# A change to a kernel

A Trainium2 kernel in Tile. Each change is traced through the code before it is run; then its result is given, and at the end why.

## The inputs

From the reference program:

~~~python
kernel_name = 'mk_adaln_ffn_d1_seqx_r2_2e9d1d'
~~~

The reference program's inputs, by name, type and shape:

~~~text
x: float32 [8, 512, 2048]
itok_B_0_23: int32 [8]
L0_cond_W: float32 [2048, 2048]
L0_cond_b: float32 [2048]
L0_cond_lora_As: float32 [32, 2048, 16]
L0_cond_lora_Bs: float32 [32, 16, 2048]
L0_ffn_route_w: float32 [8, 2048]
L0_ffn_A: float32 [8, 16, 2048]
L0_ffn_Bw: float32 [8, 2048, 16]
~~~

## The kernel

This version passes the check below.

~~~python
from contextlib import ExitStack
import concourse.bass as bass
import concourse.tile as tile
from concourse import mybir
from concourse.bass import ds, ts
from concourse.masks import make_identity
from concourse._compat import with_exitstack
F32 = mybir.dt.float32
I32 = mybir.dt.int32
ALU = mybir.AluOpType
AX = mybir.AxisListType
COND_SCALING = 2.0
@with_exitstack
def kernel_body(
    ctx: ExitStack,
    tc: tile.TileContext,
    x: bass.AP,
    itok: bass.AP,
    w: bass.AP,
    bias: bass.AP,
    cond_a: bass.AP,
    cond_b: bass.AP,
    proj: bass.AP,
    ffn_b: bass.AP,
    out: bass.AP,
):
    nc = tc.nc
    P = 128
    Q = 32
    NQ = P // Q
    B, T, D = x.shape
    DO = w.shape[0]
    NP = proj.shape[1]
    ER = ffn_b.shape[0]
    E = NP - ER
    R = ER // E
    NJ = D // P
    NO = DO // P
    DQ = D // NQ
    TPB = T // P
    NT = B * TPB
    TPU = 2
    NU = NT // TPU
    XB = 5
    HJ = NJ // 2
    HN = D // 512 // 2
    NA = NP + R
    assert B * R == P and ER == P and DO == D and B == 2 * NQ
    const = ctx.enter_context(tc.tile_pool(name="const", bufs=1))
    xpool = ctx.enter_context(tc.tile_pool(name="xpool", bufs=1))
    qpool = ctx.enter_context(tc.tile_pool(name="qpool", bufs=2))
    tpool = ctx.enter_context(tc.tile_pool(name="tpool", bufs=3))
    small = ctx.enter_context(tc.tile_pool(name="small", bufs=2))
    dram = ctx.enter_context(tc.tile_pool(name="dram", bufs=1, space=bass.MemoryType.DRAM))
    wctx = ctx.enter_context(ExitStack())
    wpool = wctx.enter_context(tc.tile_pool(name="wpool", bufs=1))
    ps_s = ctx.enter_context(tc.tile_pool(name="ps_s", bufs=2, space=bass.MemoryType.PSUM))
    ps_c = wctx.enter_context(tc.tile_pool(name="ps_c", bufs=1, space=bass.MemoryType.PSUM))
    ctx.enter_context(tc.manual_schedule())
    warm = const.tile([P, P], F32, name="warm")
    nc.vector.memset(warm, 1.0)
    warm_a = const.tile([P, 2], F32, name="warm_a")
    nc.vector.memset(warm_a[:, :1], 1.0)
    it_i = const.tile([P, B], I32, name="it_i")
    pj = wpool.tile([P, NO, NP], F32, name="pj")
    proj_v = proj.rearrange("(c p) e -> p c e", p=P)
    def load_pj(c0, c1, eng=nc.sync):
        eng.dma_start(out=pj[:, c0:c1, :], in_=proj_v[:, c0:c1, :])
    w_tiles = []
    def load_w(oc):
        wt = wpool.tile([P, D], F32, tag="w", bufs=4, name=f"w_{oc}")
        nc.sync.dma_start(out=wt, in_=w[ts(oc, P), :])
        w_tiles.append(wt)
    load_pj(0, 1, nc.scalar)
    load_w(0)
    load_w(1)
    load_pj(3, 5)
    load_w(2)
    load_pj(5, 8)
    load_w(3)
    x_tiles = {}
    xpools = {k: xpool for k in range(3)}
    def load_x(u):
        xt = xpools[u % XB].tile([P, TPU, D], F32, tag=f"x{u % XB}", name=f"x_{u}")
        for k in range(TPU):
            b, r = divmod(TPU * u + k, TPB)
            nc.sync.dma_start(out=xt[:, k, :], in_=x[b, ts(r, P), :])
        x_tiles[u] = xt
    ident = const.tile([P, P], F32, name="ident")
    make_identity(nc, ident)
    nc.scalar.copy(warm_a[:, 1:2], warm_a[:, :1])
    load_pj(1, 3, nc.scalar)
    nc.scalar.dma_start(out=it_i, in_=itok.to_broadcast([P, B]))
    pm = ps_s.tile([P, P], F32, tag="s", name="pm")
    for _ in range(14):
        nc.tensor.matmul(pm, warm, warm, start=True, stop=True)
    own_i = const.tile([P, B], I32, name="own_i")
    nc.gpsimd.iota(own_i, pattern=[[-R, B]], base=0, channel_multiplier=1)
    quad_i = const.tile([P, NQ, 2], I32, name="quad_i")
    nc.gpsimd.iota(
        quad_i, pattern=[[1 - 2 * R * NQ, NQ], [-R * NQ, 2]], base=0, channel_multiplier=NQ
    )
    rank_i = const.tile([P, E], I32, name="rank_i")
    nc.gpsimd.iota(rank_i, pattern=[[-1, E]], base=E, channel_multiplier=0)
    own = const.tile([P, B], F32, name="own")
    nc.vector.tensor_copy(own, own_i)
    ge0 = const.tile([P, B], F32, name="ge0")
    nc.vector.tensor_scalar(ge0, own, 0.0, None, ALU.is_ge)
    mask = const.tile([P, B], F32, name="mask")
    nc.vector.tensor_scalar(mask, own, float(R - 1), None, ALU.is_le)
    nc.vector.tensor_tensor(mask, mask, ge0, ALU.mult)
    rank = const.tile([P, E], F32, name="rank")
    nc.vector.tensor_copy(rank, rank_i)
    raw = qpool.tile([P, 2, D], F32, tag="q", name="raw")
    ad_b = raw[:, 0, :]
    ad_ar = raw[:, 1, :].rearrange("p (k d) -> p k d", k=NQ)
    fb = const.tile([P, D], F32, name="fb")
    bias_o = const.tile([P, NO], F32, name="bias_o")
    it_f = const.tile([P, B], F32, name="it_f")
    def load_adapters_b():
        nc.vector.tensor_scalar(it_f, it_i, float(R), None, ALU.mult)
        row_f = const.tile([P, B], F32, name="row_f")
        nc.vector.tensor_tensor(row_f, it_f, own, ALU.add)
        nc.vector.tensor_tensor(row_f, row_f, mask, ALU.mult)
        brow_f = const.tile([P, 1], F32, name="brow_f")
        nc.vector.tensor_reduce(brow_f, row_f, AX.X, ALU.add)
        brow_i = const.tile([P, 1], I32, name="brow_i")
        nc.vector.tensor_copy(brow_i, brow_f)
        nc.gpsimd.indirect_dma_start(
            out=ad_b,
            out_offset=None,
            in_=cond_b,
            in_offset=bass.IndirectOffsetOnAxis(ap=brow_i, axis=0),
        )
        nc.gpsimd.dma_start(out=bias_o, in_=bias)
    def load_adapters_a():
        quad = const.tile([P, B], F32, name="quad")
        nc.vector.tensor_copy(quad, quad_i.rearrange("p i h -> p (i h)"))
        nc.vector.tensor_tensor(quad, quad, mask, ALU.mult)
        base = const.tile([P, 1], F32, name="base")
        nc.vector.tensor_reduce(base, quad, AX.X, ALU.add)
        odd = const.tile([P, 1], F32, name="odd")
        nc.vector.tensor_reduce(
            odd, mask.rearrange("p (i h) -> p h i", h=2)[:, 1, :], AX.X, ALU.add
        )
        it_q = const.tile([P, NQ, 2], F32, name="it_q")
        nc.vector.tensor_scalar(
            it_q, it_f.rearrange("p (k h) -> p k h", h=2), float(NQ), None, ALU.mult
        )
        arow_f = const.tile([P, NQ], F32, name="arow_f")
        nc.vector.tensor_tensor(arow_f, it_q[:, :, 1], it_q[:, :, 0], ALU.subtract)
        nc.vector.tensor_scalar(arow_f, arow_f, odd, base, ALU.mult, ALU.add)
        nc.vector.tensor_tensor(arow_f, arow_f, it_q[:, :, 0], ALU.add)
        arow_i = const.tile([P, NQ], I32, name="arow_i")
        nc.vector.tensor_copy(arow_i, arow_f)
        for m in range(NQ):
            nc.gpsimd.indirect_dma_start(
                out=ad_ar[:, m, :],
                out_offset=None,
                in_=cond_a.rearrange("s (i d) -> (s i) d", i=NQ),
                in_offset=bass.IndirectOffsetOnAxis(ap=arow_i[:, m : m + 1], axis=0),
            )
    one = const.tile([P, NQ, Q], F32, name="one")
    own4 = const.tile([P, NQ], F32, name="own4")
    hls = []
    def fill_constants():
        nc.vector.memset(one, 0.0)
        nc.vector.memset(one[:, :, R : R + 1], 1.0)
        nc.vector.tensor_reduce(
            own4, mask.rearrange("p (g h) -> p g h", h=2), AX.X, ALU.add
        )
        for k in range(2):
            h = const.tile([P, NQ, Q], F32, name=f"hls_{k}")
            nc.vector.memset(h, 0.0)
            nc.vector.tensor_copy(h[:, :, R : R + 1], own4.unsqueeze(2))
            hls.append(h)
    JC = NJ * 3 // 4
    cms = [const.tile([P, n, NA + R], F32, name=f"cm_{n}") for n in (JC, NJ - JC)]
    def cm(j):
        return cms[j // JC][:, j % JC, :]
    def place_a(b, copy):
        for k, part in enumerate(cms):
            n = part.shape[1]
            copy(part[:, :, ds(b % 2 * NA, R)], ad_aT[:, ds(k * JC, n), ts(b, R)])
    ad_aT = const.tile([P, NJ, P], F32, name="ad_aT")
    ad_bT = tpool.tile([P, NJ, P], F32, tag="t", name="ad_bT")
    g4 = const.tile([P, B, NP], F32, name="g4")
    GRP = 512 // NP
    groups = [(j0, min(GRP, NJ - j0)) for j0 in range(0, NJ, GRP)]
    def turn(dst, src, h):
        nc.vector.transpose(
            dst[:, ts(h, HJ), :].rearrange("p j (g t) -> p g j t", t=Q),
            src.rearrange("p g (j a) -> p g j a", a=Q)[:, :, ts(h, HJ), :],
        )
    xq_tiles = {}
    moves = [(g, i) for i in range(NQ) for g in range(NQ)]
    def shuffle(u, ms, copy):
        if not ms:
            return
        if u not in xq_tiles:
            xq_tiles[u] = qpool.tile([P, TPU, NQ, DQ], F32, tag="q", name=f"xq_{u}")
        for g, i in ms:
            copy(xq_tiles[u][ts(i, Q), :, g, :], x_tiles[u][ts(g, Q), :, ts(i, DQ)])
    xT_tiles = {}
    def turn_x(t, h):
        if t >= NT:
            return
        if h == 0:
            xT_tiles[t] = tpool.tile([P, NJ, P], F32, tag="t", name=f"xT_{t}")
        u, k = divmod(t, TPU)
        turn(xT_tiles[t], xq_tiles[u][:, k], h)
    pcs = [
        ps_c.tile([P, GRP, NP], F32, name=f"pc_{j0}") for j0, n in groups
    ]
    wv_tiles = {}
    def chunk_w(oc):
        copies = (nc.scalar.copy, nc.vector.tensor_copy)
        wv = [
            wpool.tile([P, HJ, P], F32, tag=f"wv{h}", bufs=2, name=f"wv{h}_{oc}")
            for h in range(2)
        ]
        wr = w_tiles[oc].rearrange("p (i j a) -> p j i a", i=NQ, a=Q)
        for h in range(2):
            wv_tiles[oc, h] = wv[h]
            dst = wv[h].rearrange("p j (i a) -> p j i a", a=Q)
            n = HJ // 2 if oc == 0 else HJ
            for k in range(HJ // n):
                copy = copies[1 - k] if oc == 0 else copies[h]
                copy(dst[:, ts(k, n)], wr[:, ds(h * HJ + k * n, n)])
        if oc + 4 < NO:
            if oc in (0, 1):
                load_pj(8 + 4 * oc, 12 + 4 * oc)
            load_w(oc + 4)
    def fold_w(oc):
        for q, (pc, (j0, n)) in enumerate(zip(pcs, groups)):
            for k in range(n):
                h, j = divmod(j0 + k, HJ)
                nc.tensor.matmul(
                    pc[:, k, :],
                    wv_tiles[oc, h][:, j, :],
                    pj[:, oc, :],
                    start=(oc == 0 and k == 0),
                    stop=(oc == NO - 1),
                    skip_group_check=True,
                )
            if oc == NO - 1:
                copy = nc.scalar.copy if q % 2 == 0 else nc.vector.tensor_copy
                copy(cms[j0 // JC][:, ds(j0 % JC, n), R:NA], pc[:, :n, :])
    bp = wpool.tile([P, NP], F32, name="bp")
    def fold_bias(js):
        for j in js:
            if j == 0:
                nc.vector.tensor_scalar(bp, pj[:, 0, :], bias_o[:, :1], None, ALU.mult)
            else:
                nc.vector.scalar_tensor_tensor(
                    bp, pj[:, j, :], bias_o[:, j : j + 1], bp, ALU.mult, ALU.add
                )
    def turn_adapters(g):
        pt = ps_s.tile([P, 4, P], F32, tag="s", name=f"pbT_{g}")
        for k in range(4):
            nc.tensor.transpose(pt[:, k, :], ad_b[:, ts(4 * g + k, P)], ident)
        nc.scalar.copy(ad_bT[:, ts(g, 4), :], pt)
    g_sb = wpool.tile([P, NP], F32, name="g_sb")
    g_dram = dram.tile([P, NP], F32, name="g_dram")
    def project_bias():
        pb = ps_s.tile([P, NP], F32, tag="s", name="pb")
        nc.tensor.matmul(
            pb, one.rearrange("p i s -> p (i s)"), bp, start=True, stop=True
        )
        nc.vector.tensor_copy(g4, pb.unsqueeze(1).to_broadcast([P, B, NP]))
    def project_adapters():
        pg = ps_s.tile([P, NP], F32, tag="s", name="pg")
        for j in range(NO):
            nc.tensor.matmul(
                pg, ad_bT[:, j, :], pj[:, j, :], start=(j == 0), stop=(j == NO - 1)
            )
        nc.vector.tensor_scalar(g_sb, pg, COND_SCALING, None, ALU.mult)
        nc.sync.dma_start(out=g_dram, in_=g_sb)
        for i in range(NQ):
            nc.sync.dma_start(
                out=g4[ds(i * Q, R)], in_=g_dram.rearrange("(b r) e -> r b e", r=R)
            )
    chunk_w(0)
    for oc in range(NO):
        if oc + 1 < NO:
            chunk_w(oc + 1)
        fold_w(oc)
        if oc == 2:
            fill_constants()
        if oc == 4:
            load_adapters_b()
        if oc == 7:
            load_adapters_a()
        if 8 <= oc < 12:
            turn_adapters(oc - 8)
        if oc in (9, 10):
            fold_bias(range(8 * (oc - 9), 8 * (oc - 8)))
        if oc == 8:
            load_x(0)
            shuffle(0, moves[6:], nc.gpsimd.tensor_copy)
        if oc == 11:
            nc.sync.dma_start(out=fb, in_=ffn_b)
            load_x(1)
            load_x(2)
            project_bias()
        if oc in (10, 11):
            turn(ad_aT, ad_ar, oc - 10)
        if oc == 11:
            for b in range(2):
                place_a(b, nc.vector.tensor_copy)
        if oc == 12:
            project_adapters()
        if oc in (12, 13, 14):
            shuffle(0, moves[2 * (oc - 12) : 2 * (oc - 11)], nc.scalar.copy)
        if oc == 14:
            for h in range(2):
                turn_x(0, h)
    wctx.close()
    ps_h = ctx.enter_context(tc.tile_pool(name="ps_h", bufs=2, space=bass.MemoryType.PSUM))
    ps_o = ctx.enter_context(tc.tile_pool(name="ps_o", bufs=2, space=bass.MemoryType.PSUM))
    xpool2 = ctx.enter_context(tc.tile_pool(name="xpool2", bufs=1))
    xpools.update({k: xpool2 for k in range(3, XB)})
    ph_tiles = {}
    hT_tiles = {}
    wh_tiles = {}
    pw_tiles = {}
    whT_tiles = {}
    po_tiles = {}
    def batch_of(t):
        return t // TPB
    def heads(t, j0, j1):
        s = batch_of(t) % 2
        if j0 == 0:
            pool, tag = (ps_h, "h") if t else (ps_s, "s")
            ph_tiles[t] = pool.tile([P, 512], F32, tag=tag, name=f"ph_{t}")[:, :NA]
        for j in range(j0, j1):
            nc.tensor.matmul(
                ph_tiles[t],
                xT_tiles[t][:, j, :],
                cm(j)[:, ds(s * R, NA)],
                start=(j == 0),
                stop=(j == NJ - 1),
            )
    def turn_low(t):
        s = batch_of(t) % 2
        h = hls[t % 2]
        nc.vector.tensor_tensor(
            h[:, :, :R],
            ph_tiles[t][:, ds(s * NP, R)].unsqueeze(1).to_broadcast([P, NQ, R]),
            own4.unsqueeze(2).to_broadcast([P, NQ, R]),
            ALU.mult,
        )
        hT = small.tile([P, P], F32, tag="hT", name=f"hT_{t}")
        nc.vector.transpose(hT, h.rearrange("p g s -> p (g s)"))
        hT_tiles[t] = hT
    def add_low(t):
        b = batch_of(t)
        nc.tensor.matmul(
            ph_tiles[t][:, ds((1 - b % 2) * R, NP)],
            hT_tiles.pop(t),
            g4[:, b, :],
            start=False,
            stop=True,
            skip_group_check=True,
        )
    def route(t):
        s = batch_of(t) % 2
        ph = ph_tiles.pop(t)[:, ds((1 - s) * R, NP)]
        top = small.tile([P, 1], F32, tag="top", name=f"top_{t}")
        nc.vector.tensor_reduce(top, ph[:, ER:NP], AX.X, ALU.max)
        key = small.tile([P, E], F32, tag="key", name=f"key_{t}")
        nc.vector.scalar_tensor_tensor(key, ph[:, ER:NP], top, rank, ALU.is_equal, ALU.mult)
        win = small.tile([P, 1], F32, tag="win", name=f"win_{t}")
        nc.vector.tensor_reduce(win, key, AX.X, ALU.max)
        rw = small.tile([P, E], F32, tag="rw", name=f"rw_{t}")
        nc.vector.tensor_scalar(rw, rank, win, top, ALU.is_equal, ALU.mult)
        wh = small.tile([P, ER], F32, tag="wh", name=f"wh_{t}")
        nc.vector.tensor_tensor(
            wh.rearrange("p (e r) -> p e r", r=R),
            ph[:, :ER].rearrange("p (e r) -> p e r", r=R),
            rw.unsqueeze(2).to_broadcast([P, E, R]),
            ALU.mult,
        )
        wh_tiles[t] = wh
    def turn_heads(t):
        pw = ps_s.tile([P, P], F32, tag="s", name=f"pw_{t}")
        nc.tensor.transpose(pw, wh_tiles.pop(t), ident)
        pw_tiles[t] = pw
    def keep_heads(t):
        whT_tiles[t] = small.tile([P, P], F32, tag="whT", name=f"whT_{t}")
        nc.scalar.copy(whT_tiles[t], pw_tiles.pop(t))
    def bank(tag, n):
        pool, shape = {
            "h": (ps_h, [P, 512]), "s": (ps_s, [P, 512]), "o": (ps_o, [P, HN, 512])
        }[tag]
        b = pool.tile(shape, F32, tag=tag, name=f"pe_{tag}")
        return n, (b[:, 0, :] if tag == "o" else b)[:, :n]
    ends = {
        (NT - 2, 0): (("o", 512), ("o", 512)),
        (NT - 2, 1): (("h", 512), ("s", 512)),
        (NT - 1, 0): (("h", 512), ("o", 512)),
        (NT - 1, 1): (("o", 512), ("h", 256), ("s", 256)),
    }
    def delta(t, h, within=None):
        c0 = h * D // 2
        if (t, h) in ends:
            cuts = ends[t, h]
        else:
            po = ps_o.tile([P, HN, 512], F32, tag="o", name=f"po_{t}_{h}")
            cuts = [(512, po[:, k, :]) for k in range(HN)]
            po_tiles[t, h] = [(ds(c0, D // 2), po.rearrange("p n d -> p (n d)"))]
        c = c0
        for cut in cuts:
            if (t, h) in ends:
                cut = bank(*cut)
                po_tiles.setdefault((t, h), []).append((ds(c, cut[0]), cut[1]))
            n, part = cut
            nc.tensor.matmul(part, whT_tiles[t], fb[:, ds(c, n)], start=True, stop=True)
            c += n
            if within:
                within()
                within = None
    def add_delta(t, h, n=None):
        u, k = divmod(t, TPU)
        pieces = po_tiles[t, h]
        po_tiles[t, h] = pieces[n:] if n else []
        for m, (cols, part) in enumerate(pieces[:n]):
            xs = x_tiles[u][:, k, cols]
            nc.vector.tensor_tensor(xs, xs, part, ALU.add)
            if (t, h) in ends:
                store(t, cols, nc.scalar if t == NT - 1 and m % 2 else nc.sync)
            elif h == 1:
                store(t, ds(0, D))
    def store(t, cols, eng=nc.sync):
        u, k = divmod(t, TPU)
        b, r = divmod(t, TPB)
        eng.dma_start(out=out[b, ts(r, P), cols], in_=x_tiles[u][:, k, cols])
    def piece(n):
        return divmod(n - 3, 2) if 0 <= n - 3 < 2 * NT else (-1, -1)
    def shuffle_slot(n):
        u, k = divmod(n + 6, 4)
        if 0 < u < NU:
            ms = moves[4 * k : 4 * k + 4]
            na = 3 if k == 2 else 2
            shuffle(u, ms[na:], nc.gpsimd.tensor_copy)
            return u, ms[:na]
        return u, ()
    for u in range(3, XB):
        load_x(u)
    for n in (-2, -1):
        shuffle(*shuffle_slot(n), nc.gpsimd.tensor_copy)
    for n in range(2 * NT + 4):
        t, h = divmod(n, 2)
        if t < NT:
            heads(t, h * HJ, h * HJ + HJ // 2)
            if n == 2:
                add_low(0)
            if n == 3:
                turn_heads(0)
            heads(t, h * HJ + HJ // 2, (h + 1) * HJ)
        if h == 0 and 0 < t <= NT:
            route(t - 1)
        tp, hp = piece(n - 1)
        if tp >= 0:
            add_delta(tp, hp)
        turn_x(t + 1, h)
        if h == 1 and 0 < t <= NT:
            keep_heads(t - 1)
        u, ms = shuffle_slot(n)
        shuffle(u, ms, nc.gpsimd.tensor_copy if n == 2 else nc.scalar.copy)
        if h == 1 and t < NT:
            turn_low(t)
        last = n in (2 * NT - 1, 2 * NT)
        if last:
            delta(*piece(n), (lambda: add_low(t)) if h else (lambda: turn_heads(t - 1)))
            if h == 1:
                add_delta(*piece(n), 1)
        elif piece(n)[0] >= 0:
            delta(*piece(n))
        if h == 1 and 0 < t < NT and not last:
            add_low(t)
        if h == 1 and t < NT:
            b, k = divmod(t, TPB)
            if k == 0 and 0 < b < B - 1:
                place_a(b + 1, nc.gpsimd.tensor_copy)
        if h == 0 and 1 < t <= NT and not last:
            turn_heads(t - 1)
        tq, hq = piece(n - 5)
        u, k = divmod(tq, TPU)
        if tq >= 0 and hq == 1 and k == TPU - 1 and u + XB < NU:
            load_x(u + XB)
def kernel(
    x,
    itok_B_0_23,
    L0_cond_W,
    L0_cond_b,
    L0_cond_lora_As,
    L0_cond_lora_Bs,
    L0_ffn_route_w,
    L0_ffn_A,
    L0_ffn_Bw,
):
    import numpy as np
    import concourse.bacc as bacc
    from concourse.bass_utils import run_bass_kernel_spmd
    slots, d, r = L0_cond_lora_As.shape
    e, do, _ = L0_ffn_Bw.shape
    laid = {
        "x": np.asarray(x),
        "itok": np.asarray(itok_B_0_23).reshape(1, -1),
        "w": np.asarray(L0_cond_W),
        "bias": np.asarray(L0_cond_b).reshape(-1, 128).T,
        "cond_a": np.asarray(L0_cond_lora_As).transpose(0, 2, 1).reshape(slots * r, d),
        "cond_b": np.asarray(L0_cond_lora_Bs).reshape(slots * r, -1),
        "proj": np.concatenate(
            [np.asarray(L0_ffn_A).reshape(e * r, -1), np.asarray(L0_ffn_route_w)]
        ).T,
        "ffn_b": np.asarray(L0_ffn_Bw).transpose(0, 2, 1).reshape(e * r, do),
    }
    nc = bacc.Bacc("TRN2", target_bir_lowering=False, num_devices=1)
    arrays, args = {}, []
    for name, a in laid.items():
        a = np.ascontiguousarray(a)
        arrays[f"in_{name}_dram"] = a
        args.append(
            nc.dram_tensor(
                f"in_{name}_dram", a.shape, mybir.dt.from_np(a.dtype), kind="ExternalInput"
            ).ap()
        )
    args.append(nc.dram_tensor("out_0_dram", x.shape, F32, kind="ExternalOutput").ap())
    with tile.TileContext(nc) as tc:
        kernel_body(tc, *args)
    res = run_bass_kernel_spmd(nc, [arrays], core_ids=[0])
    return res.results[0]["out_0_dram"]
~~~

## The check

Each version is built for the chip and then run in the instruction-level simulator with its race detector on. The run must end, and the outputs must be finite and agree with the reference within bounds. A version can fail by a data race, a semaphore race, a deadlock, NaN or inf, wrong values, a read of memory that it has not written, or a refusal by the build. The simulator fills memory that was never written with NaN and refuses most reads of bytes that still belong to an earlier tile. Tile gives a tile its slot at its first write; tiles of one tag take their slots in the order in which the code first writes them, while other ready work may be reordered; a deadlock over slots is found when the kernel is built.

## Change 1, to the kernel above

~~~diff
--- before.py
+++ after.py
@@ -44,14 +44,12 @@
     XB = 5
     HJ = NJ // 2
     HN = D // 512 // 2
-    NA = NP + R
     assert B * R == P and ER == P and DO == D and B == 2 * NQ
     const = ctx.enter_context(tc.tile_pool(name="const", bufs=1))
     xpool = ctx.enter_context(tc.tile_pool(name="xpool", bufs=1))
     qpool = ctx.enter_context(tc.tile_pool(name="qpool", bufs=2))
     tpool = ctx.enter_context(tc.tile_pool(name="tpool", bufs=3))
     small = ctx.enter_context(tc.tile_pool(name="small", bufs=2))
-    dram = ctx.enter_context(tc.tile_pool(name="dram", bufs=1, space=bass.MemoryType.DRAM))
     wctx = ctx.enter_context(ExitStack())
     wpool = wctx.enter_context(tc.tile_pool(name="wpool", bufs=1))
     ps_s = ctx.enter_context(tc.tile_pool(name="ps_s", bufs=2, space=bass.MemoryType.PSUM))
@@ -96,10 +94,6 @@
         nc.tensor.matmul(pm, warm, warm, start=True, stop=True)
     own_i = const.tile([P, B], I32, name="own_i")
     nc.gpsimd.iota(own_i, pattern=[[-R, B]], base=0, channel_multiplier=1)
-    quad_i = const.tile([P, NQ, 2], I32, name="quad_i")
-    nc.gpsimd.iota(
-        quad_i, pattern=[[1 - 2 * R * NQ, NQ], [-R * NQ, 2]], base=0, channel_multiplier=NQ
-    )
     rank_i = const.tile([P, E], I32, name="rank_i")
     nc.gpsimd.iota(rank_i, pattern=[[-1, E]], base=E, channel_multiplier=0)
     own = const.tile([P, B], F32, name="own")
@@ -113,16 +107,16 @@
     nc.vector.tensor_copy(rank, rank_i)
     raw = qpool.tile([P, 2, D], F32, tag="q", name="raw")
     ad_b = raw[:, 0, :]
-    ad_ar = raw[:, 1, :].rearrange("p (k d) -> p k d", k=NQ)
+    ad_ar = raw[:, 1, :]
     fb = const.tile([P, D], F32, name="fb")
     bias_o = const.tile([P, NO], F32, name="bias_o")
-    it_f = const.tile([P, B], F32, name="it_f")
+    brow_f = const.tile([P, 1], F32, name="brow_f")
     def load_adapters_b():
+        it_f = const.tile([P, B], F32, name="it_f")
         nc.vector.tensor_scalar(it_f, it_i, float(R), None, ALU.mult)
         row_f = const.tile([P, B], F32, name="row_f")
         nc.vector.tensor_tensor(row_f, it_f, own, ALU.add)
         nc.vector.tensor_tensor(row_f, row_f, mask, ALU.mult)
-        brow_f = const.tile([P, 1], F32, name="brow_f")
         nc.vector.tensor_reduce(brow_f, row_f, AX.X, ALU.add)
         brow_i = const.tile([P, 1], I32, name="brow_i")
         nc.vector.tensor_copy(brow_i, brow_f)
@@ -134,57 +128,32 @@
         )
         nc.gpsimd.dma_start(out=bias_o, in_=bias)
     def load_adapters_a():
-        quad = const.tile([P, B], F32, name="quad")
-        nc.vector.tensor_copy(quad, quad_i.rearrange("p i h -> p (i h)"))
-        nc.vector.tensor_tensor(quad, quad, mask, ALU.mult)
-        base = const.tile([P, 1], F32, name="base")
-        nc.vector.tensor_reduce(base, quad, AX.X, ALU.add)
-        odd = const.tile([P, 1], F32, name="odd")
+        arow_i = const.tile([P, 1], I32, name="arow_i")
+        nc.vector.tensor_copy(arow_i, brow_f)
+        nc.gpsimd.indirect_dma_start(
+            out=ad_ar,
+            out_offset=None,
+            in_=cond_a,
+            in_offset=bass.IndirectOffsetOnAxis(ap=arow_i, axis=0),
+        )
+    half = const.tile([P, 2], F32, name="half")
+    def fill_constants():
         nc.vector.tensor_reduce(
-            odd, mask.rearrange("p (i h) -> p h i", h=2)[:, 1, :], AX.X, ALU.add
-        )
-        it_q = const.tile([P, NQ, 2], F32, name="it_q")
-        nc.vector.tensor_scalar(
-            it_q, it_f.rearrange("p (k h) -> p k h", h=2), float(NQ), None, ALU.mult
-        )
-        arow_f = const.tile([P, NQ], F32, name="arow_f")
-        nc.vector.tensor_tensor(arow_f, it_q[:, :, 1], it_q[:, :, 0], ALU.subtract)
-        nc.vector.tensor_scalar(arow_f, arow_f, odd, base, ALU.mult, ALU.add)
-        nc.vector.tensor_tensor(arow_f, arow_f, it_q[:, :, 0], ALU.add)
-        arow_i = const.tile([P, NQ], I32, name="arow_i")
-        nc.vector.tensor_copy(arow_i, arow_f)
-        for m in range(NQ):
-            nc.gpsimd.indirect_dma_start(
-                out=ad_ar[:, m, :],
-                out_offset=None,
-                in_=cond_a.rearrange("s (i d) -> (s i) d", i=NQ),
-                in_offset=bass.IndirectOffsetOnAxis(ap=arow_i[:, m : m + 1], axis=0),
-            )
-    one = const.tile([P, NQ, Q], F32, name="one")
-    own4 = const.tile([P, NQ], F32, name="own4")
-    hls = []
-    def fill_constants():
-        nc.vector.memset(one, 0.0)
-        nc.vector.memset(one[:, :, R : R + 1], 1.0)
-        nc.vector.tensor_reduce(
-            own4, mask.rearrange("p (g h) -> p g h", h=2), AX.X, ALU.add
-        )
-        for k in range(2):
-            h = const.tile([P, NQ, Q], F32, name=f"hls_{k}")
-            nc.vector.memset(h, 0.0)
-            nc.vector.tensor_copy(h[:, :, R : R + 1], own4.unsqueeze(2))
-            hls.append(h)
+            half, mask.rearrange("p (k h) -> p h k", h=2), AX.X, ALU.add
+        )
     JC = NJ * 3 // 4
-    cms = [const.tile([P, n, NA + R], F32, name=f"cm_{n}") for n in (JC, NJ - JC)]
-    def cm(j):
-        return cms[j // JC][:, j % JC, :]
-    def place_a(b, copy):
-        for k, part in enumerate(cms):
-            n = part.shape[1]
-            copy(part[:, :, ds(b % 2 * NA, R)], ad_aT[:, ds(k * JC, n), ts(b, R)])
-    ad_aT = const.tile([P, NJ, P], F32, name="ad_aT")
+    parts = (JC, NJ - JC)
+    cs = [const.tile([P, n, NP], F32, name=f"c_{n}") for n in parts]
+    ms = {0: [const.tile([P, n, NP], F32, name=f"m0_{n}") for n in parts]}
+    ad_q = const.tile([P, NQ, 4, P], F32, name="ad_q")
+    def spread_a(q, k, copy):
+        src = ad_ar[ts(k, Q), :].rearrange("p (i j a) -> p j i a", i=NQ, a=Q)
+        dst = ad_q[ts(q, Q), k].rearrange("p j (i a) -> p j i a", a=Q)
+        copy(dst[:, :3], src[:, ds(3 * q, 3)])
+        copy(dst[:, 3:], src[:, ds(JC + q, 1)])
     ad_bT = tpool.tile([P, NJ, P], F32, tag="t", name="ad_bT")
     g4 = const.tile([P, B, NP], F32, name="g4")
+    c0b = const.tile([P, NP], F32, name="c0b")
     GRP = 512 // NP
     groups = [(j0, min(GRP, NJ - j0)) for j0 in range(0, NJ, GRP)]
     def turn(dst, src, h):
@@ -192,6 +161,11 @@
             dst[:, ts(h, HJ), :].rearrange("p j (g t) -> p g j t", t=Q),
             src.rearrange("p g (j a) -> p g j a", a=Q)[:, :, ts(h, HJ), :],
         )
+    eyes = const.tile([P, NQ, Q], F32, name="eyes")
+    nc.vector.tensor_reduce(
+        eyes[:, 0, :], ident.rearrange("p (q c) -> p c q", c=Q), AX.X, ALU.add
+    )
+    nc.vector.tensor_copy(eyes[:, 1:, :], eyes[:, :1, :].to_broadcast([P, NQ - 1, Q]))
     xq_tiles = {}
     moves = [(g, i) for i in range(NQ) for g in range(NQ)]
     def shuffle(u, ms, copy):
@@ -231,7 +205,7 @@
             if oc in (0, 1):
                 load_pj(8 + 4 * oc, 12 + 4 * oc)
             load_w(oc + 4)
-    def fold_w(oc):
+    def fold_w(oc, within=None):
         for q, (pc, (j0, n)) in enumerate(zip(pcs, groups)):
             for k in range(n):
                 h, j = divmod(j0 + k, HJ)
@@ -244,8 +218,12 @@
                     skip_group_check=True,
                 )
             if oc == NO - 1:
-                copy = nc.scalar.copy if q % 2 == 0 else nc.vector.tensor_copy
-                copy(cms[j0 // JC][:, ds(j0 % JC, n), R:NA], pc[:, :n, :])
+                k, jk = divmod(j0, JC)
+                c, m = (part[k][:, ds(jk, n), :] for part in (cs, ms[0]))
+                nc.scalar.copy(c, pc[:, :n, :])
+                nc.vector.tensor_tensor(m, m, c, ALU.add)
+            if q == 2 and within:
+                within()
     bp = wpool.tile([P, NP], F32, name="bp")
     def fold_bias(js):
         for j in js:
@@ -261,13 +239,10 @@
             nc.tensor.transpose(pt[:, k, :], ad_b[:, ts(4 * g + k, P)], ident)
         nc.scalar.copy(ad_bT[:, ts(g, 4), :], pt)
     g_sb = wpool.tile([P, NP], F32, name="g_sb")
-    g_dram = dram.tile([P, NP], F32, name="g_dram")
     def project_bias():
         pb = ps_s.tile([P, NP], F32, tag="s", name="pb")
-        nc.tensor.matmul(
-            pb, one.rearrange("p i s -> p (i s)"), bp, start=True, stop=True
-        )
-        nc.vector.tensor_copy(g4, pb.unsqueeze(1).to_broadcast([P, B, NP]))
+        nc.tensor.matmul(pb, warm, bp, start=True, stop=True)
+        nc.vector.tensor_copy(c0b, pb)
     def project_adapters():
         pg = ps_s.tile([P, NP], F32, tag="s", name="pg")
         for j in range(NO):
@@ -275,53 +250,99 @@
                 pg, ad_bT[:, j, :], pj[:, j, :], start=(j == 0), stop=(j == NO - 1)
             )
         nc.vector.tensor_scalar(g_sb, pg, COND_SCALING, None, ALU.mult)
-        nc.sync.dma_start(out=g_dram, in_=g_sb)
-        for i in range(NQ):
-            nc.sync.dma_start(
-                out=g4[ds(i * Q, R)], in_=g_dram.rearrange("(b r) e -> r b e", r=R)
+    def spread_g(ks):
+        for k in ks:
+            pq = ps_s.tile([P, NP], F32, tag="s", name=f"pq_{k}")
+            nc.tensor.matmul(
+                pq,
+                eyes[ts(k, Q)].rearrange("p q c -> p (q c)"),
+                g_sb[ts(k, Q), :],
+                start=True,
+                stop=True,
+                tile_position=(k * Q, 0),
             )
+            for h in range(2):
+                nc.vector.tensor_scalar(
+                    g4[:, 2 * k + h, :], pq, half[:, h : h + 1], None, ALU.mult
+                )
+    pieces = [(0, 3 * q, (q,) * 3) for q in range(NQ)] + [(1, 0, (0, 1)), (1, 2, (2, 3))]
+    def adapter_products(b, some, banks):
+        for n in range(3):
+            for z in some:
+                part, j0, qs = pieces[z]
+                if n < len(qs):
+                    q = qs[n]
+                    nc.tensor.matmul(
+                        banks[z][:, n, :],
+                        ad_q[ts(q, Q), b // 2, n if part == 0 else 3, :],
+                        g4[ts(q, Q), b, :],
+                        start=True,
+                        stop=True,
+                        tile_position=(q * Q, 0),
+                    )
+    def place(b, z):
+        part, j0, qs = pieces[z]
+        return part, ms[b % 2][part][:, ds(j0, len(qs)), :], cs[part][:, ds(j0, len(qs)), :]
+    def first_products(some):
+        banks = {
+            z: ps_s.tile([P, GRP, NP], F32, tag="s", name=f"pa_{z}") for z in some
+        }
+        adapter_products(0, some, banks)
+        for z in some:
+            _, m, _ = place(0, z)
+            nc.vector.tensor_copy(m, banks[z][:, : len(pieces[z][2]), :])
     chunk_w(0)
     for oc in range(NO):
         if oc + 1 < NO:
             chunk_w(oc + 1)
-        fold_w(oc)
+        fold_w(
+            oc,
+            {
+                13: lambda: spread_g((2, 3)),
+                14: lambda: first_products((2, 3)),
+            }.get(oc),
+        )
         if oc == 2:
             fill_constants()
         if oc == 4:
             load_adapters_b()
         if oc == 7:
             load_adapters_a()
-        if 8 <= oc < 12:
-            turn_adapters(oc - 8)
+        for g in {8: (0,), 9: (1, 2), 10: (3,)}.get(oc, ()):
+            turn_adapters(g)
         if oc in (9, 10):
             fold_bias(range(8 * (oc - 9), 8 * (oc - 8)))
         if oc == 8:
             load_x(0)
+            for k in range(NQ):
+                for q in range(3):
+                    spread_a(q, k, nc.gpsimd.tensor_copy)
             shuffle(0, moves[6:], nc.gpsimd.tensor_copy)
         if oc == 11:
+            for k in range(NQ):
+                spread_a(3, k, nc.scalar.copy)
             nc.sync.dma_start(out=fb, in_=ffn_b)
             load_x(1)
             load_x(2)
             project_bias()
-        if oc in (10, 11):
-            turn(ad_aT, ad_ar, oc - 10)
-        if oc == 11:
-            for b in range(2):
-                place_a(b, nc.vector.tensor_copy)
-        if oc == 12:
             project_adapters()
         if oc in (12, 13, 14):
             shuffle(0, moves[2 * (oc - 12) : 2 * (oc - 11)], nc.scalar.copy)
+        if oc == 12:
+            spread_g((0, 1))
+        if oc == 13:
+            first_products((0, 1))
         if oc == 14:
+            first_products((4, 5))
             for h in range(2):
                 turn_x(0, h)
     wctx.close()
     ps_h = ctx.enter_context(tc.tile_pool(name="ps_h", bufs=2, space=bass.MemoryType.PSUM))
     ps_o = ctx.enter_context(tc.tile_pool(name="ps_o", bufs=2, space=bass.MemoryType.PSUM))
     xpool2 = ctx.enter_context(tc.tile_pool(name="xpool2", bufs=1))
+    ms[1] = [xpool2.tile([P, n, NP], F32, name=f"m1_{n}") for n in parts]
     xpools.update({k: xpool2 for k in range(3, XB)})
     ph_tiles = {}
-    hT_tiles = {}
     wh_tiles = {}
     pw_tiles = {}
     whT_tiles = {}
@@ -329,47 +350,25 @@
     def batch_of(t):
         return t // TPB
     def heads(t, j0, j1):
-        s = batch_of(t) % 2
         if j0 == 0:
             pool, tag = (ps_h, "h") if t else (ps_s, "s")
-            ph_tiles[t] = pool.tile([P, 512], F32, tag=tag, name=f"ph_{t}")[:, :NA]
+            ph_tiles[t] = pool.tile([P, 512], F32, tag=tag, name=f"ph_{t}")[:, :NP]
+        m = ms[batch_of(t) % 2]
         for j in range(j0, j1):
             nc.tensor.matmul(
                 ph_tiles[t],
                 xT_tiles[t][:, j, :],
-                cm(j)[:, ds(s * R, NA)],
+                m[j // JC][:, j % JC, :],
                 start=(j == 0),
                 stop=(j == NJ - 1),
             )
-    def turn_low(t):
-        s = batch_of(t) % 2
-        h = hls[t % 2]
-        nc.vector.tensor_tensor(
-            h[:, :, :R],
-            ph_tiles[t][:, ds(s * NP, R)].unsqueeze(1).to_broadcast([P, NQ, R]),
-            own4.unsqueeze(2).to_broadcast([P, NQ, R]),
-            ALU.mult,
-        )
-        hT = small.tile([P, P], F32, tag="hT", name=f"hT_{t}")
-        nc.vector.transpose(hT, h.rearrange("p g s -> p (g s)"))
-        hT_tiles[t] = hT
-    def add_low(t):
-        b = batch_of(t)
-        nc.tensor.matmul(
-            ph_tiles[t][:, ds((1 - b % 2) * R, NP)],
-            hT_tiles.pop(t),
-            g4[:, b, :],
-            start=False,
-            stop=True,
-            skip_group_check=True,
-        )
     def route(t):
-        s = batch_of(t) % 2
-        ph = ph_tiles.pop(t)[:, ds((1 - s) * R, NP)]
+        hl = small.tile([P, NP], F32, tag="hl", name=f"hl_{t}")
+        nc.vector.tensor_tensor(hl, ph_tiles.pop(t), c0b, ALU.add)
         top = small.tile([P, 1], F32, tag="top", name=f"top_{t}")
-        nc.vector.tensor_reduce(top, ph[:, ER:NP], AX.X, ALU.max)
+        nc.vector.tensor_reduce(top, hl[:, ER:NP], AX.X, ALU.max)
         key = small.tile([P, E], F32, tag="key", name=f"key_{t}")
-        nc.vector.scalar_tensor_tensor(key, ph[:, ER:NP], top, rank, ALU.is_equal, ALU.mult)
+        nc.vector.scalar_tensor_tensor(key, hl[:, ER:NP], top, rank, ALU.is_equal, ALU.mult)
         win = small.tile([P, 1], F32, tag="win", name=f"win_{t}")
         nc.vector.tensor_reduce(win, key, AX.X, ALU.max)
         rw = small.tile([P, E], F32, tag="rw", name=f"rw_{t}")
@@ -377,11 +376,31 @@
         wh = small.tile([P, ER], F32, tag="wh", name=f"wh_{t}")
         nc.vector.tensor_tensor(
             wh.rearrange("p (e r) -> p e r", r=R),
-            ph[:, :ER].rearrange("p (e r) -> p e r", r=R),
+            hl[:, :ER].rearrange("p (e r) -> p e r", r=R),
             rw.unsqueeze(2).to_broadcast([P, E, R]),
             ALU.mult,
         )
         wh_tiles[t] = wh
+    def fold_adapter(b):
+        banks = {}
+        for z in range(0, 4, 2):
+            po = ps_o.tile([P, HN, 512], F32, tag="o", name=f"pa_{b}_{z}")
+            for k in range(2):
+                banks[z + k] = po[:, k, : GRP * NP].rearrange("p (j e) -> p j e", e=NP)
+        for z in (4, 5):
+            banks[z] = ps_s.tile([P, GRP, NP], F32, tag="s", name=f"pa_{b}_{z}")
+        adapter_products(b, range(4), banks)
+        adapter_products(b, (4, 5), banks)
+        for z in range(6):
+            part, m, c = place(b, z)
+            pa = banks[z][:, : len(pieces[z][2]), :]
+            if z < 2:
+                nc.vector.tensor_tensor(m, c, pa, ALU.add)
+            else:
+                nc.scalar.copy(m, pa)
+        for z in range(2, 6):
+            part, m, c = place(b, z)
+            nc.gpsimd.tensor_tensor(m, m, c, ALU.add)
     def turn_heads(t):
         pw = ps_s.tile([P, P], F32, tag="s", name=f"pw_{t}")
         nc.tensor.transpose(pw, wh_tiles.pop(t), ident)
@@ -449,41 +468,40 @@
         load_x(u)
     for n in (-2, -1):
         shuffle(*shuffle_slot(n), nc.gpsimd.tensor_copy)
+    def folds(n):
+        t, h = divmod(n, 2)
+        b, k = divmod(t, TPB)
+        return b + 1 if h == 1 and k == 2 and 0 <= b < B - 1 else None
     for n in range(2 * NT + 4):
         t, h = divmod(n, 2)
         if t < NT:
             heads(t, h * HJ, h * HJ + HJ // 2)
-            if n == 2:
-                add_low(0)
             if n == 3:
                 turn_heads(0)
             heads(t, h * HJ + HJ // 2, (h + 1) * HJ)
-        if h == 0 and 0 < t <= NT:
-            route(t - 1)
         tp, hp = piece(n - 1)
-        if tp >= 0:
+        if tp >= 0 and not folds(n - 1):
             add_delta(tp, hp)
         turn_x(t + 1, h)
+        if h == 1 and t < NT:
+            route(t)
         if h == 1 and 0 < t <= NT:
             keep_heads(t - 1)
-        u, ms = shuffle_slot(n)
-        shuffle(u, ms, nc.gpsimd.tensor_copy if n == 2 else nc.scalar.copy)
-        if h == 1 and t < NT:
-            turn_low(t)
-        last = n in (2 * NT - 1, 2 * NT)
-        if last:
-            delta(*piece(n), (lambda: add_low(t)) if h else (lambda: turn_heads(t - 1)))
-            if h == 1:
+        u, ms_u = shuffle_slot(n)
+        shuffle(u, ms_u, nc.gpsimd.tensor_copy if n == 2 else nc.scalar.copy)
+        if folds(n):
+            fold_adapter(folds(n))
+        elif n == 2 * NT:
+            delta(*piece(n), lambda: turn_heads(t - 1))
+        else:
+            if folds(n - 1):
+                delta(*piece(n - 1))
+                add_delta(*piece(n - 1))
+            if piece(n)[0] >= 0:
+                delta(*piece(n))
+            if n == 2 * NT - 1:
                 add_delta(*piece(n), 1)
-        elif piece(n)[0] >= 0:
-            delta(*piece(n))
-        if h == 1 and 0 < t < NT and not last:
-            add_low(t)
-        if h == 1 and t < NT:
-            b, k = divmod(t, TPB)
-            if k == 0 and 0 < b < B - 1:
-                place_a(b + 1, nc.gpsimd.tensor_copy)
-        if h == 0 and 1 < t <= NT and not last:
+        if h == 0 and 1 < t < NT:
             turn_heads(t - 1)
         tq, hq = piece(n - 5)
         u, k = divmod(tq, TPU)
~~~

### Trace

1. Hunks, in the diff's order.
- `NA` and the `dram` pool go.
- The `quad_i` iota goes.
- `ad_ar` becomes flat `[P, D]`; `brow_f` is hoisted, `it_f` becomes local.
- `load_adapters_a` becomes one gather by `brow_f`. `one`, `own4`, `hls`, `cms`, `ad_aT` go. `half`, `cs`, `ms[0]`, `ad_q`, `spread_a` arrive.
- `c0b` and `eyes` are added.
- `fold_w` gains `within`; its last trip writes `cs` and adds into `ms[0]`.
- `project_bias` uses `warm`. The DRAM round trip goes. `spread_g`, `pieces`, `adapter_products`, `first_products` add row-tiled matmuls on tag `s`.
- The `oc` loop is re-timed; `ms[1]` lives in `xpool2`.
- `heads` reads `ms`; `turn_low` and `add_low` go; `route` adds `c0b` into `hl`.
- `fold_adapter` uses tags `o` and `s`.
- Main loop: `route(t)` moves to `h == 1`; `folds(n)` defers one `delta`.

2. Sizes. The asserts give B=8, R=16, ER=128, E=8, NP=136. The `pj` loads end at 16, so NO=NJ=16, D=2048, HN=2, JC=12, GRP=3. `groups` has six entries, the last (15,1). PSUM holds 6+2 banks in the first phase and 2+2+4 in the second, unchanged. `folds` fires only at `k == 2`, so it needs TPB ≥ 3; x is [8, 512, 2048], so T is 512 and TPB is 4.

3. Does SBUF still fit? Bytes per partition, small tiles taken at 32:
- `xpool` 49152, `qpool` 32768, `tpool` 24576.
- `wpool` 8704+32768+16384+544+544 = 58944.
- `small` 2×(544+4×32+512+512) = 3392.
- `const`: 14×32 + 64 + 3×512 + `fb` 8192 + `cs` 8704 + `ms[0]` 8704 + `ad_q` 8192 + `g4` 4352 + `c0b` 544 = 40736.

The total is 209568. The Trainium skill, "SBUF — State Buffer", gives about 208 KiB usable, which leaves about 3,200. After `wctx.close()` the total is 209568−58944+32768+8704 = 192096. Both phases fit.

4. Gather and `spread_a`. `brow_f[p] = it[p//16]*16 + p%16` is written at `oc == 4` and read at `oc == 7`. `cond_a` rows are (slot, r), so partition p holds A of batch p//16, rank p%16. `spread_a(q, k)` copies partitions 32k..32k+31 to quadrant q. Columns j = 3q..3q+2 go to slots 0..2, and j = 12+q goes to slot 3. q=0..2 run at `oc == 8` and q=3 at `oc == 11`, so all of `ad_q` is written before its first read at `oc == 13`. The inner order `(i a)` equals that of `wv` and `xT`.

5. `eyes`, `half`, `g4`. `eyes[p, q, c]` is 1 where p%32 == c, so `pq[(q c), e] = g_sb[32k+c, e]`. `half[p, h]` sums `mask[p, 2k+h]` over k and is 1 where (p//16)%2 == h. Thus `g4[32q+c, 2k+h]` keeps only the 16 rows of batch 2k+h. `g_sb` is written at `oc == 11`, after `ad_bT` is complete at `oc == 10`. `lhsT` and `rhs` both start at partition 32k, matching `tile_position=(k * Q, 0)`. `c0b` is the column sum of `bp`, since `warm` is all 1.0. The values hold.

6. Is `ms[0]` written before `tensor_tensor(m, m, c, ALU.add)`? Pieces 0,1 are written at `oc == 13`, pieces 2,3 inside `fold_w(14)`, pieces 4,5 at `oc == 14`. They cover j = 0..11, 12..13 and 14..15. At `oc == 15`, j0=9 gives `divmod` (0,9), j0=12 gives (1,0), j0=15 gives (1,3) with n=1. Every read finds written bytes. Each product has `start=True, stop=True`, so a later clear of the bank's bits spoils no open sum.

7. Which row tile writes which bank? For z = 0..3, `qs = (q,)*3`: one row tile per bank. In `fold_adapter`, `po[:, 0]` and `po[:, 1]` are separate 2 KiB banks. For z = 4, 5, `qs` is `(0, 1)` and `(2, 3)`. `adapter_products(0, (4, 5), banks)` issues:
- n=0, z=4: `tile_position=(0, 0)` into `pa_4[:, 0, :]`.
- n=0, z=5: `(64, 0)` into `pa_5[:, 0, :]`.
- n=1, z=4: `(32, 0)` into `pa_4[:, 1, :]`.
- n=1, z=5: `(96, 0)` into `pa_5[:, 1, :]`.

`pa_4` is `[P, 3, 136]` fp32, 1632 bytes, one bank, and every output spans all 128 partitions. Row tiles 0 and 32 therefore write one bank on all four quadrants, as do row tiles 64 and 96.

8. Does anything separate those writes? The four matmuls follow each other on TensorE. The columns are disjoint (0..135 and 136..271), and no wait joins them. The copy into `m` comes only after all four. The Trainium skill, "TensorE: Matmul & The Clock Gate", states that matmuls start and end in program order, but that different row groups run concurrently, about 4 ns apart. The one matmul in between uses a third row tile and so overlaps too. The Trainium skill, "PSUM — Partial Sum Buffer", states that different row tiles must not access one bank at once, that software has to synchronise them, and that such writes raise the collision error at 4 or more fp32 columns. Here there are 136. This is an unordered bank conflict, first at `oc == 14` and again in each of the seven `fold_adapter` calls.

9. Slots of tag `s` before the main loop. The order is `pbT_0..3`, `pb`, `pg`, `pq_0..3`, `pa_0..5`, `ph_0`. At most two are live, and each reader is written before the tile two places later. `raw` is last read at `oc == 11`, before `xq_1` needs its slot. No cycle forms.

10. Main loop by hand. At n=1, `route(0)` frees `ph_0`. At n=3 come `turn_heads(0)`, `route(1)`, `keep_heads(0)`, `delta(0,0)`; `wh_0` is read before `wh_2` is written at n=5. First fold, n=5 (t=2): `add_delta(0,1)` frees the last `o` tile and `keep_heads(1)` frees `pw_1`, so both `o` and both `s` slots are free. At n=6, `add_delta` is skipped, then `delta(1,0)`, `add_delta(1,0)`, `delta(1,1)` run, and `turn_heads(2)` takes an `s` slot that ScalarE has read out. In `fold_adapter` GpSimd touches only `m` and `c` in SBUF. Batch b+1 overwrites the `ms` half last read by batch b−1.

11. Last trips. `b < B - 1` keeps folds out of batch 7, so `ends` is untouched. At n=2NT−1, `delta(NT-2,0)` takes two free `o` slots and one piece is added. At n=2NT the other piece is added, and the `h` slot is free because `route(NT-2)` ran three trips earlier. The waits removed with `turn_low` and `add_low` guarded only removed tiles.

12. Weighing. Values, first writes, slots and space close, space by about 3,200 bytes. The pair of row tiles sharing `pa_4`, and likewise `pa_5`, is present on every schedule and comes first, in `first_products((4, 5))`. The forecast is a PSUM bank conflict; a pass remains possible if the detector counts TensorE queue order as ordering.

Verdict before the run: it fails with a data race (chance of passing: 36 in 100).

### Result

The version failed with a data race.

~~~text
PsumBankConflict: PSUM bank conflict (core 0): PE WRITE(pa_4_664) and the earlier PE WRITE(pa_4_664) both use PSUM bank 1, partitions 0-31, and nothing orders them: the earlier instruction is PE instruction #304 and engine PE is only synchronized with PE instructions through #296. PSUM collision: two Tensor Engine matmuls from different row tiles (stationary operands at SBUF partitions 0 and 32, tiling mode 32x128) write the same PSUM bank quadrant (partitions 0-127 and 0-127) without ordering. The PE array runs different row tiles of one tiling mode concurrently; on trn2 this is NRT error 1004 (PSUM_COLLISION) at 4 or more fp32 columns per matmul and silently wrong sums at 1-2 columns.
Prior Instruction I-666 :  PE Matmult wait:S[DVE_49]>=62 out=[dt.float32@pa_4_664_set:[[408, 128], [1, 136]]] in=[dt.float32@g4_145_set:[[1088, 32], [1, 136]], dt.float32@ad_q_143_set+384:[[2048, 32], [1, 128]]] start_tensor_calc=True stop_tensor_calc=True tile_size=(32, 128) tile_position=(0, 0) 
Current Instruction I-668 :  PE Matmult out=[dt.float32@pa_4_664_set+136:[[408, 128], [1, 136]]] in=[dt.float32@g4_145_set+34816:[[1088, 32], [1, 136]], dt.float32@ad_q_143_set+65920:[[2048, 32], [1, 128]]] start_tensor_calc=True stop_tensor_calc=True tile_size=(32, 128) tile_position=(32, 0)  update:S[PE_49]+=10
~~~

## Trying a fix

Steps 7 and 8 found it: I-666 and I-668 are z=4 at n=0 and n=1, whose `qs` of `(0, 1)` gives `tile_position` (0, 0) and (32, 0) inside `pa_4`. `pa_5` repeats it with 64 and 96. Each bank needs one row tile.

~~~diff
--- before.py
+++ after.py
@@ -146,10 +146,11 @@
     cs = [const.tile([P, n, NP], F32, name=f"c_{n}") for n in parts]
     ms = {0: [const.tile([P, n, NP], F32, name=f"m0_{n}") for n in parts]}
-    ad_q = const.tile([P, NQ, 4, P], F32, name="ad_q")
+    ad_q = const.tile([P, NQ, 5, P], F32, name="ad_q")
     def spread_a(q, k, copy):
         src = ad_ar[ts(k, Q), :].rearrange("p (i j a) -> p j i a", i=NQ, a=Q)
         dst = ad_q[ts(q, Q), k].rearrange("p j (i a) -> p j i a", a=Q)
         copy(dst[:, :3], src[:, ds(3 * q, 3)])
-        copy(dst[:, 3:], src[:, ds(JC + q, 1)])
+        if q < 2:
+            copy(dst[:, 3:], src[:, ds(JC + 2 * q, 2)])
     ad_bT = tpool.tile([P, NJ, P], F32, tag="t", name="ad_bT")
     g4 = const.tile([P, B, NP], F32, name="g4")
@@ -266,5 +267,5 @@
                     g4[:, 2 * k + h, :], pq, half[:, h : h + 1], None, ALU.mult
                 )
-    pieces = [(0, 3 * q, (q,) * 3) for q in range(NQ)] + [(1, 0, (0, 1)), (1, 2, (2, 3))]
+    pieces = [(0, 3 * q, (q,) * 3) for q in range(NQ)] + [(1, 2 * q, (q,) * 2) for q in range(2)]
     def adapter_products(b, some, banks):
         for n in range(3):
@@ -275,5 +276,5 @@
                     nc.tensor.matmul(
                         banks[z][:, n, :],
-                        ad_q[ts(q, Q), b // 2, n if part == 0 else 3, :],
+                        ad_q[ts(q, Q), b // 2, n if part == 0 else 3 + n, :],
                         g4[ts(q, Q), b, :],
                         start=True,
~~~

Quadrant 0 now holds j = 12, 13 and quadrant 1 holds j = 14, 15 in slots 3 and 4, so all six pieces keep one row tile per bank, in both callers. Slots 3 and 4 of quadrants 2 and 3 are never read. `ad_q` grows by 2048 bytes, to 211616 of about 212,800 per partition, leaving about 1,200. That margin and the `fold_adapter` calls, not reached before the failure, are the remaining risks. Chance of passing: 84 in 100.

The patched version passed the check.

The pass bears out one row tile per bank, the fit in SBUF and the `fold_adapter` calls in the simulator; the patched version was not run on a chip. It cures the fault without adding a wait. The sentence "Each bank needs one row tile" is stricter than the rule: a bank may take writes from two row tiles if a wait orders them. It gives up 2048 bytes per partition, two unread slots on quadrants 2 and 3, and the spread of j = 12..15 over four row tiles, now two. The edits to `ad_q`, `spread_a`, `pieces` and the slot index ran together, so none is proven alone.

## Why change 1 failed

The rule is that two TensorE matmuls from different row tiles of one tiling mode must not write one PSUM bank quadrant unordered, disjoint columns or not. The Trainium skill, "PSUM — Partial Sum Buffer", gives it. The kernel before the change had no row-tiled matmul, so queue order was enough there. By the skill page a chip would be harmed too, at 136 columns per matmul (not run).

The trace in hindsight. Steps 7 and 8 decided it and hold. Step 11 is false in "guarded only removed tiles": `turn_low` read `ph_tiles[t]`, and `add_low` wrote it and read `g4`; both tiles stay. The slip changed nothing. Step 9's order leaves out `pm`, the first tile of tag `s`; nothing reads it, so its slot is free early and the conclusion stands.

The result settles step 12's doubt: queue order does not count as ordering across row tiles of one tiling mode. The patched version keeps `folds` and passes. Step 3 guessed the padding of small tiles; its total 209568 recounts, and the patched version builds with 2048 bytes more. No second fault showed once the shared banks were gone.

To carry over. When a change adds matmuls with `tile_position`, list for each PSUM bank the row tiles that write it. Two row tiles of one tiling mode writing one bank quadrant with no wait or explicit drain between them collide even on disjoint columns, and TensorE queue order does not separate them.
